# A change to a kernel

A Trainium2 kernel in raw Bass. Each change is traced through the code before it is run; then its result is given, and at the end why.

## The inputs

From the reference program:

~~~python
kernel_name = 'mk_decoder_postln_d1_seqx_r4_19af16'
~~~

The reference program's inputs, by name, type and shape:

~~~text
x: float32 [32, 128, 256]
ctx_2048: float32 [32, 128, 512]
mask_BxS2_fk1: float32 [32, 128]
L0_attn_Wq: float32 [256, 256]
L0_attn_Wk: float32 [256, 256]
L0_attn_Wv: float32 [256, 256]
L0_attn_conv_q: float32 [256, 4]
L0_attn_conv_k: float32 [256, 4]
L0_attn_conv_v: float32 [256, 4]
L0_attn_Wb: float32 [256, 4]
L0_attn_fir_s: float32 [256, 3]
L0_attn_fir_m: float32 [256, 15]
L0_attn_fir_l: float32 [256, 64]
L0_attn_gW1: float32 [5376, 512]
L0_attn_gb1: float32 [512]
L0_attn_gW2: float32 [512, 20]
L0_attn_gb2: float32 [20]
L0_attn_log_tau: float32 [4]
L0_attn_eps_logit: float32 [4, 5]
L0_attn_norm_w: float32 [64]
L0_attn_Wo: float32 [256, 256]
L0_xattn_W_src: float32 [512, 512]
L0_xattn_b_src: float32 [512]
L0_xattn_W_tgt: float32 [256, 256]
L0_xattn_b_tgt: float32 [256]
L0_xattn_W_out: float32 [256, 512]
L0_xattn_b_out: float32 [256]
L0_ffn_w_router: float32 [8, 256]
L0_ffn_wg: float32 [8, 256, 352]
L0_ffn_wu: float32 [8, 256, 352]
L0_ffn_wd: float32 [8, 352, 256]
L0_ffn_wg_s: float32 [256, 352]
L0_ffn_wu_s: float32 [256, 352]
L0_ffn_wd_s: float32 [352, 256]
~~~

## The kernel

This version passes the check below. Parts that the changes do not touch are left out, as marked.

~~~python
import math
import concourse.bass as bass
from concourse import mybir
from contextlib import ExitStack, contextmanager
B, L, D = 32, 128, 256
H, DV = 4, 64
NP = 5
TAPS = 4
FIRS = (3, 15, 64)
CTX = 512
XH, XD = 8, 32
GH = 512
NE, EH = 8, 352
KD = D // 128
BLK = 512
BB = BLK // L
NBLK = B * L // BLK
CB = 32
NC = L // CB
# ... lines 20 to 24 left out
HT = -(-EH // 128)
HR = [min(128, EH - 128 * t) for t in range(HT)]
# ... lines 27 to 32 left out
HK = DV // FC
# ... lines 34 to 60 left out
def staged_pair_loop(eng, count, *stages):
    most = max(lag for _, lag in stages)
    fill = most + most % 2 + 2
    def turn(n):
        for step, lag in stages:
            if 0 <= n - lag < count:
                step((n - lag) // 2, (n - lag) % 2)
    for n in range(fill):
        turn(n)
    with eng.Fori(fill // 2, count // 2) as j:
        for u in range(2):
            for step, lag in stages:
                step(j + (u - lag) // 2, (u - lag) % 2)
    for n in range(count, count + most):
        turn(n)
def overlapped_pairs(eng, count, *steps):
    pairs = count // 2
    first = min(lag for _, _, lag in steps)
    last = max(lag for _, _, lag in steps)
    def turn(j):
        for step, u, lag in steps:
            if 0 <= j - lag < pairs:
# ... lines 83 to 85 left out
    with eng.Fori(last + 1, pairs + first) as j:
        for step, u, lag in steps:
            step(j - lag, u)
    for j in range(pairs + first, pairs + last):
# ... lines 90 to 92 left out
def is_early(j, u, count):
    return isinstance(j, int) and 2 * j + u < count
# ... lines 95 to 97 left out
    def signal(name):
        taken.append(nc.alloc_semaphore(name))
        return taken[-1]
# ... lines 101 to 117 left out
def build_constants(nc, M):
    with signals(nc) as signal, ExitStack() as ctx:
# ... lines 120 to 129 left out
        def _(sp):
# ... lines 131 to 133 left out
            sp.dma_start(norm_w[0:DV, :], M.norm_w_dram).then_inc(loaded, 16)
            sp.dma_start(norm_w[DV:128, :], M.norm_w_dram).then_inc(loaded, 16)
# ... lines 136 to 180 left out
def project(nc, M):
# ... lines 182 to 184 left out
    with signals(nc) as signal, ExitStack() as ctx:
        def sb(name, shape):
            return ctx.enter_context(nc.sbuf_tensor(name, shape, fp32))
# ... lines 188 to 201 left out
        GPART = DV // NBLK
        gsum = sb("gate_rows", [80, GPART, GH])
        gpart = sb("gate_part", [80, 2, GPART, GH])
        psum = ctx.enter_context(nc.psum_tensor("proj_psum", [128, 8, BLK], fp32))
# ... lines 206 to 233 left out
        def _(sp):
# ... lines 235 to 239 left out
            def load_x(j, u):
# ... lines 241 to 247 left out
            pair_loop(sp, NBLK, load_x)
        @block.tensor
        def _(pe):
# ... lines 251 to 259 left out
            def derived(j, u):
# ... lines 261 to 264 left out
                for q in range(BB):
                    tok = slice(q * L, q * L + L)
# ... lines 267 to 274 left out
                for g in range(BB // 2):
                    pe.wait_ge(v_kept, 2 * n + g)
                    for q in (2 * g, 2 * g + 1):
                        for t in range(KD):
                            at = (q % 2) * D + t * 128
                            mm = pe.transpose(psum[:, V_BANK, at:at + 128],
# ... lines 281 to 283 left out
                    for q in (2 * g, 2 * g + 1):
                        for h in range(H):
                            rows = slice((h % 2) * DV, (h % 2) * DV + DV)
                            at = (2 * (q % 2) + h // 2) * L
                            kT = qkv[rows, u, KD + h // 2, q * L:q * L + L]
                            mm = pe.matmul(psum[:, G_BANK + h % 2, at:at + L], kT, kT, start=True, stop=True)
# ... lines 290 to 294 left out
        def _(act):
# ... lines 296 to 329 left out
            def store_qk(j, u):
                act.wait_ge(silu_done, NT * (2 * j + u) + 2 * KD)
                for i, dst in enumerate((M.qT_dram, M.kT_dram)):
                    act.dma_start(dst[:, bass.ds((2 * j + u) * BLK, BLK)].rearrange("(k p) n -> p k n", p=128),
                                  qkv[:, u, KD * i:KD * i + KD, :]).then_inc(qk_stored[u], 16)
            def store_decays(j, u):
                n = 2 * j + u
                act.wait_ge(nd_done, BB * (n + 1))
                for c in range(NC):
                    rows = slice(c * CB, c * CB + CB)
                    act.dma_start(M.nd_dram[bass.ds(BB * n, BB), :, rows, :].rearrange("b h t c -> t (b h) c"),
                                  ndG[rows, u, :, :, rows].rearrange("t b h c -> t (b h) c")).then_inc(nd_stored[u], 16)
                act.dma_start(M.ndg_dram[bass.ds(BB * n, BB)].rearrange("b t n -> t b n"),
                              ndG[:, u, :, :, :].rearrange("t b h c -> t b (h c)")).then_inc(nd_stored[u], 16)
            staged_pair_loop(act, NBLK, (convolved, 0), (store_qk, 0), (small, 1), (store_decays, 2))
            for u in range(2):
                act.wait_ge(qk_stored[u], 32 * (NBLK // 2))
                act.wait_ge(nd_stored[u], 16 * (NC + 1) * (NBLK // 2))
        @block.vector
        def _(dve):
            dve.memset(headsel[:, :], 0.0).then_inc(taps_step, 1)
            dve.wait_ge(taps_step, 1)
            dve.memset(headsel[0:DV, 0:1], 1.0)
            dve.memset(headsel[DV:128, 1:2], 1.0).then_inc(sel_set, 1)
# ... lines 354 to 372 left out
            def decays(j, u):
# ... lines 374 to 395 left out
                dve.wait_ge(nd_stored[u], 16 * (NC + 1) * j)
# ... lines 397 to 437 left out
def invert_and_filter(nc, M):
    NFIR = len(FIRS)
    with signals(nc) as signal, ExitStack() as ctx:
        def sb(name, shape):
            return ctx.enter_context(nc.sbuf_tensor(name, shape, fp32))
        def sem(name):
            return signal(name)
        nd = sb("neg_decay_blocks", [128, NC, CB, CB])
        inv = sb("inverses", [128, NC, CB, CB])
        prod = sb("products", [128, 2, 2, (CB - 1) * (CB - 1)])
        toep = sb("toep", [REACH, 2, NFIR, QUART, TC])
        window = sb("window", [REACH, 2, NQ, B, FC])
        psum = ctx.enter_context(nc.psum_tensor("fir_psum", [128, 2, FC, NQ * B], fp32))
# ... lines 451 to 457 left out
        blank = sem("window_blank")
# ... lines 459 to 464 left out
        def _(sp):
            sp.dma_start(nd[:, :, :, :], M.nd_dram.rearrange("b h (c i) j -> (b h) c i j", i=CB)).then_inc(nd_in, 16)
            sp.wait_ge(blank, 2)
# ... lines 468 to 485 left out
                                 M.value[first:last, chunk, :, :].rearrange("p k b c -> p (k b c)")).then_inc(window_in[u], 16)
            load_window(0, 0)
            load(0, 0)
            load_window(0, 1)
            load(0, 1)
            with sp.Fori(1, NFC // 2) as j:
                for u in range(2):
                    load_window(j, u)
                    load(j, u)
            for g in range(2):
                sp.wait_ge(inv_row[g], CB - 1)
            sp.dma_start(M.inv_dram.rearrange("b h (c i) j -> (b h) c i j", i=CB), inv[:, :, :, :]).then_inc(inv_stored, 16)
            sp.wait_ge(inv_stored, 16)
        @block.gpsimd
        def _(pool):
            pool.memset(toep[:, :, :, :, :], 0.0).then_inc(blank, 1)
            pool.memset(window[:, :, :, :, :], 0.0).then_inc(blank, 1)
        @block.tensor
        def _(pe):
            def filters(j, u):
                n = 2 * j + u
                pe.wait_ge(window_in[u], 16 * NQ * (j + 1))
                pe.wait_ge(fir_kept[u], PIECES * j)
                for w in range(2):
                    pe.wait_ge(toep_in[w], 32 * (n + 1))
                    for c in range(TC):
                        mm = pe.matmul(psum[0:NFIR * QUART, u, TC * w + c, :], toep[:, w, :, :, c].rearrange("p f t -> p (f t)"),
                                       window[:, u, :, :, TC * w + c].rearrange("p q b -> p (q b)"), start=True, stop=True)
                    mm.then_inc(half_done[w], 1)
            pair_loop(pe, NFC, filters)
        @block.scalar
        def _(act):
            def keep(j, u):
                n = 2 * j + u
                act.wait_ge(half_done[1], n + 1)
                for q in range(NQ):
                    for f in range(NFIR):
                        act.activation(M.filtered[q * QUART:(q + 1) * QUART, f, bass.ds(n, 1), :, :].rearrange("p k b c -> p (k b) c"),
                                       psum[f * QUART:(f + 1) * QUART, u, :, q * B:(q + 1) * B].rearrange("p c b -> p b c"),
                                       ACT.Copy).then_inc(fir_kept[u], 1)
            pair_loop(act, NFC, keep)
        @block.vector
        def _(dve):
            dve.memset(inv[:, :, :, :], 0.0).then_inc(inv_set, 1)
            dve.wait_ge(inv_set, 1)
            for c in range(NC):
                ins = dve.memset(inv[:, c, :, :].rearrange("p k i -> p (k i)")[:, 0:CB * CB:CB + 1], 1.0)
            ins.then_inc(inv_set, 1)
            dve.wait_ge(inv_set, 2)
            dve.wait_ge(nd_in, 16)
            for i in range(1, CB):
                for g in range(2):
                    blocks = slice(2 * g, 2 * g + 2)
                    if i > 1:
                        dve.wait_ge(inv_row[g], i - 1)
                    p = prod[:, g, :, 0:i * i].rearrange("p c (k j) -> p c k j", j=i)
                    dve.tensor_tensor(p, inv[:, blocks, 0:i, 0:i], wide(nd[:, blocks, i, 0:i], [128, 2, i, i], 2),
                                      ALU.mult).then_inc(inv_mul[g], 1)
                for g in range(2):
                    blocks = slice(2 * g, 2 * g + 2)
                    dve.wait_ge(inv_mul[g], i)
                    p = prod[:, g, :, 0:i * i].rearrange("p c (k j) -> p c k j", j=i)
                    dve.tensor_reduce(inv[:, blocks, 0:i, i], p, AX.X, ALU.add).then_inc(inv_row[g], 1)
def mix_paths(nc, M):
    P, W, PW = 2, DV * H, 2 * DV * H
    PAIRS = B // P
    with signals(nc) as signal, ExitStack() as ctx:
        def sb(name, shape):
            return ctx.enter_context(nc.sbuf_tensor(name, shape, fp32))
        qT = sb("qT_tiles", [128, KD, P * L])
        kT = sb("kT_tiles", [128, KD, P * L])
        xT = sb("xT_tiles", [128, KD, P * L])
# ... lines 558 to 564 stand in the diff
        sq = sb("path_squares", [128, P, NP, D])
        stat = sb("path_stats", [128, 2, P, NP * H, 4])
        statT = sb("path_statsT", [80, P * L])
        hid = sb("gate_hiddenT", [128, GH // 128, P * L])
        lg = sb("gate_logits", [128, P, H, NP])
        ex = sb("gate_exps", [128, P, NP, H])
        hsum = sb("gate_sums", [128, 4, P, H])
        mean_sq = sb("mixed_mean_squares", [128, 2, P * H])
        mix_r = sb("mixed_inverse_norms", [128, P * H])
        own = sb("own_weighted_value", [128, P, D])
        mixed = sb("mixed", [128, P, D])
        mixT = sb("mixedT", [128, KD, P * L])
        y = sb("residual", [128, P, D])
        bn = sb("ln_stats", [128, P, 6])
        mv = sb("ln_mean_var", [128, P, 2])
        ln_r = sb("ln_inverse_std", [128, P])
        ln_s = sb("ln_shift", [128, P])
        gw1x = sb("gate_w1_x", [128, KD, GH])
        carrier = sb("carrier", [128, 1])
        psum = ctx.enter_context(nc.psum_tensor("mix_psum", [128, 8, 512], fp32))
        EVEN, ODD, CROSS, SOLVE, GATE, TAIL = 0, 1, 2, 4, 5, 7
# ... lines 586 to 592 stand in the diff
        cross_mm = signal("cross_mm")
        rows_mm = signal("solution_rows_mm")
        solved_mm = signal("delta_mm")
        masked = signal("scores_masked")
        cross_kept = signal("cross_kept")
        row_kept = signal("solution_rows_kept")
        rhs_made = signal("rhs_made")
        delta_kept = signal("delta_kept")
        delta_squared = signal("delta_squared")
        paths_squared = signal("paths_squared")
        ssq_made = signal("squares_summed")
        norms_made = signal("norms_made")
        statsT_mm = signal("statsT_mm")
        statT_kept = signal("statT_kept")
        hidden_x_mm = signal("hidden_x_mm")
        hidden_mm = signal("hidden_mm")
        gelu_done = signal("gelu_done")
        logits_mm = signal("logits_mm")
        logits_step = signal("logits_step")
        shifted = signal("logits_shifted")
        exps_done = signal("exps_done")
        probs_step = signal("probs_step")
        probs_done = signal("probs_done")
        own_weighted = signal("own_paths_weighted")
        weighted = signal("paths_weighted")
        mix_step = signal("mix_step")
        mix_summed = signal("mix_summed")
        mix_squared = signal("mix_squared")
        norm_step = signal("mix_norm_step")
        mean_made = signal("mix_mean_squares_made")
        mix_power = signal("mix_power_done")
        mix_scaled = signal("mix_scaled")
        mixT_mm = signal("mixT_mm")
        mixT_kept = signal("mixT_kept")
        output_mm = signal("output_mm")
        ln_step = signal("ln_step")
        residual_kept = signal("residual_kept")
        var_made = signal("ln_var_made")
        ln_power = signal("ln_power_done")
        shift_made = signal("ln_shift_made")
        x1_done = signal("x1_done")
        block = ctx.enter_context(nc.Block())
        def pairs(j, u):
            return bass.ds(P * (2 * j + u), P)
        def tile(j, u, t):
            return P * (2 * j + u) + t
        @block.sync
# ... lines 640 to 657 stand in the diff
                sp.dma_start(xT[:, :, :], M.xT_dram[:, cols].rearrange("(k p) n -> p k n", p=128)).then_inc(gate_in, 16)
            def load_x(j, u):
# ... lines 660 to 670 stand in the diff
                        rows = slice((h % 2) * DV, (h % 2) * DV + DV)
                        at = (2 * t + h // 2) * L
                        cols = slice(t * L, t * L + L)
                        mm = pe.matmul(psum[:, EVEN + h % 2, at:at + L], kT[rows, h // 2, cols], qT[rows, h // 2, cols],
                                       start=True, stop=True)
# ... lines 676 to 681 stand in the diff
                for t in range(P):
                    for h in range(H):
                        at = h * (L - CB)
                        mm = pe.matmul(psum[0:L - CB, CROSS + t, at:at + L - CB], nd[:, t, h, 0:L - CB],
                                       inv[:, t, h, CB:L], start=True, stop=True)
                mm.then_inc(cross_mm, 1)
            def solve_rows(c):
                rows = slice(c * CB, c * CB + CB)
# ... lines 690 to 696 stand in the diff
                    pe.wait_ge(row_kept, NC * i + c)
# ... lines 698 to 704 stand in the diff
            def delta_rows(j, u):
                i = 2 * j + u
                pe.wait_ge(row_kept, NC * (i + 1))
                pe.wait_ge(masked, i + 1)
                for t in range(P):
                    for h in range(H):
                        at = t * W + h * DV
                        mm = pe.matmul(psum[:, DELTA, at:at + DV], att[:, t, h, :], xs[:, u, at:at + DV], start=True, stop=True)
                mm.then_inc(solved_mm, 1)
            def statsT(j, u):
                i = 2 * j + u
                pe.wait_ge(norms_made, i + 1)
                for t in range(P):
                    mm = pe.transpose(psum[0:80, STATT, t * L:t * L + L], stat[:, u, t, :, :].rearrange("p a s -> p (a s)"),
                                      M.ident[:, :])
                mm.then_inc(statsT_mm, 1)
            def hidden_x(m):
                def step(j, u):
                    i = 2 * j + u
                    if m == 0:
                        pe.wait_ge(gate_in, 16 * (i + 1))
                    if m == 0 and not is_early(j, u, 1):
                        pe.wait_ge(gelu_done, 2 * i - 1)
                    if m == 2:
                        pe.wait_ge(gelu_done, 2 * i)
                    at = (m % 2) * P * L
                    for k in range(KD):
                        mm = pe.matmul(psum[:, GATE + m // 2, at:at + P * L], gw1x[:, k, m * 128:m * 128 + 128], xT[:, k, :],
                                       start=(m % 2 == 0 and k == 0), stop=False)
                    mm.then_inc(hidden_x_mm, 1)
                return step
            def hidden_stats(g):
                def step(j, u):
                    i = 2 * j + u
                    if g == 0:
                        pe.wait_ge(statT_kept, i + 1)
                    for m in (2 * g, 2 * g + 1):
                        at = (m % 2) * P * L
                        mm = pe.matmul(psum[:, GATE + g, at:at + P * L], M.gw1s[:, m * 128:m * 128 + 128], statT[:, :],
                                       start=False, stop=(m % 2 == 1))
                    mm.then_inc(hidden_mm, 1)
                return step
            def logits(j, u):
                i = 2 * j + u
                pe.wait_ge(gelu_done, 2 * (i + 1))
                for t in range(P):
                    for m in range(GH // 128):
                        mm = pe.matmul(psum[:, LOGITS, t * H * NP:t * H * NP + H * NP], hid[:, m, t * L:t * L + L],
                                       M.gw2[:, m, :], start=(m == 0), stop=(m == GH // 128 - 1))
                mm.then_inc(logits_mm, 1)
            def mixedT(j, u):
                i = 2 * j + u
                pe.wait_ge(mix_scaled, i + 1)
                pe.wait_ge(residual_kept, i)
                for t in range(P):
                    for k in range(KD):
                        at = k * P * L + t * L
                        mm = pe.transpose(psum[:, TAIL, at:at + L], mixed[:, t, k * 128:k * 128 + 128], M.ident[:, :])
                mm.then_inc(mixT_mm, 1)
            def output(j, u):
                i = 2 * j + u
                pe.wait_ge(mixT_kept, i + 1)
                for t in range(P):
                    for k in range(KD):
                        mm = pe.matmul(psum[:, TAIL, t * D:t * D + D], mixT[:, k, t * L:t * L + L], M.wo[:, k, :],
                                       start=(k == 0), stop=(k == KD - 1))
                mm.then_inc(output_mm, 1)
            pe.wait_ge(gw1x_in, 16)
            staged_pair_loop(pe, PAIRS, (hidden_x(2), 2), (output, 4), (statsT, 2), (solve_rows(2), 1), (hidden_x(3), 2),
                             (hidden_stats(0), 2), (hidden_stats(1), 2), (solve_rows(3), 1), (logits, 2), (hidden_x(0), 1),
                             (delta_rows, 1), (solve_rows(0), 0), (hidden_x(1), 1), (cross_blocks, 0), (scores, 0),
                             (mixedT, 3), (solve_rows(1), 0))
        @block.scalar
        def _(act):
            def square_delta(j, u):
                i = 2 * j + u
                act.wait_ge(delta_kept, i + 1)
                act.activation(sq[:, :, 3, :], delta[:, u, :, :], ACT.Square).then_inc(delta_squared, 1)
# ... lines 783 to 792 stand in the diff
            def keep_rows(c):
                rows = slice(c * CB, c * CB + CB)
                def step(j, u):
                    i = 2 * j + u
                    act.wait_ge(rows_mm, NC * i + c + 1)
                    act.activation(xs[rows, u, :], psum[rows, SOLVE, :], ACT.Copy).then_inc(row_kept, 1)
                return step
            def square_paths(j, u):
                i = 2 * j + u
                act.wait_ge(ssq_made, i)
                for t in range(P):
                    act.activation(sq[:, t, 0:3, :].rearrange("p f (k c) -> p (f k) c", c=FC),
                                   filtered_tile(M, tile(j, u, t)), ACT.Square)
                act.activation(sq[:, :, 4, :].rearrange("p b (k c) -> p b k c", c=FC),
                               M.value[:, :, pairs(j, u), :].rearrange("p k b c -> p b k c"), ACT.Square).then_inc(paths_squared, 1)
            def norms(j, u):
                i = 2 * j + u
                act.wait_ge(ssq_made, i + 1)
                act.activation(stat[:, u, :, :, 3], stat[:, u, :, :, 1], ACT.Sqrt).then_inc(norms_made, 1)
            def copy_stats(j, u):
                i = 2 * j + u
                act.wait_ge(statsT_mm, i + 1)
                act.wait_ge(hidden_mm, 2 * i)
                act.activation(statT[:, :], psum[0:80, STATT, 0:P * L], ACT.Copy).then_inc(statT_kept, 1)
            def gelu(g):
                def step(j, u):
                    i = 2 * j + u
                    act.wait_ge(hidden_mm, 2 * i + g + 1)
                    act.wait_ge(logits_mm, i)
                    for m in (2 * g, 2 * g + 1):
                        at = (m % 2) * P * L
                        a = act.activation(hid[:, m, :], psum[:, GATE + g, at:at + P * L], ACT.Gelu, bias=M.gb1[:, m:m + 1])
                    a.then_inc(gelu_done, 1)
                return step
            def exps(j, u):
                i = 2 * j + u
                act.wait_ge(shifted, i + 1)
                act.wait_ge(weighted, i)
                act.activation(ex[:, :, :, :].rearrange("p b f h -> p b h f"), lg[:, :, :, :], ACT.Exp).then_inc(exps_done, 1)
            def square_mix(j, u):
                i = 2 * j + u
                act.wait_ge(mix_summed, i + 1)
                act.wait_ge(x1_done, i)
                act.activation(y[:, :, :], mixed[:, :, :], ACT.Square).then_inc(mix_squared, 1)
            def copy_mixed(j, u):
                i = 2 * j + u
                act.wait_ge(mixT_mm, i + 1)
                act.wait_ge(output_mm, i)
                act.activation(mixT[:, :, :].rearrange("p k t -> p (k t)"), psum[:, TAIL, :], ACT.Copy).then_inc(mixT_kept, 1)
            def normalize(j, u):
                i = 2 * j + u
                act.wait_ge(shift_made, i + 1)
                for t in range(P):
                    a = act.activation(value_tile(M, tile(j, u, t)), chunks(y[:, t, :]), ACT.Identity, scale=ln_r[:, t:t + 1],
                                       bias=ln_s[:, t:t + 1])
                a.then_inc(x1_done, 1)
            act.wait_ge(blank, 2)
            staged_pair_loop(act, PAIRS, (normalize, 5), (square_mix, 4), (exps, 3), (square_paths, 2), (square_delta, 2),
                             (keep_rows(0), 1), (keep_cross, 1), (copy_mixed, 4), (norms, 2), (keep_rows(1), 1),
                             (copy_stats, 2), (keep_rows(2), 1), (gelu(0), 2), (gelu(1), 2), (keep_rows(3), 1))
        @block.vector
        def _(dve):
            def heads(ap):
                return ap.rearrange("p (h d) -> p h d", d=DV)
            def mask_scores(j, u):
                i = 2 * j + u
                dve.wait_ge(scores_mm, i + 1)
                dve.wait_ge(solved_mm, i)
                dve.tensor_tensor(att[:, :, :, :].rearrange("p u (a b) t -> p b (u a) t", b=2),
                                  psum[:, EVEN:ODD + 1, :].rearrange("p b (a t) -> p b a t", t=L),
                                  wide(wide(M.causal[:, :], [128, 2 * P, L], 1), [128, 2, 2 * P, L], 1),
                                  ALU.mult).then_inc(masked, 1)
            def scale_delta(j, u):
                i = 2 * j + u
                dve.wait_ge(solved_mm, i + 1)
                if not is_early(j, u, 2):
                    dve.wait_ge(mix_summed, i - 1)
                dve.tensor_tensor(heads(delta[:, u, :, :].rearrange("p b w -> p (b w)")), heads(psum[:, DELTA, :]),
                                  wide(M.rq[:, pairs(j, u), :].rearrange("p b h -> p (b h)"), [128, P * H, DV], 2),
                                  ALU.mult).then_inc(delta_kept, 1)
            def path_sums(t):
                def step(j, u):
                    i = 2 * j + u
                    if not is_early(j, u, 2):
# ... lines 877 to 882 left out
            def delta_sums(j, u):
                i = 2 * j + u
                dve.wait_ge(delta_kept, i + 1)
                for s, mag in ((0, False), (2, True)):
                    dve.tensor_reduce(stat[:, u, :, 12:16, s], delta[:, u, :, :].rearrange("p b (h d) -> p b h d", d=DV),
                                      AX.X, ALU.add, apply_absolute_value=mag)
            def square_sums(j, u):
# ... lines 890 to 892 left out
                dve.tensor_reduce(stat[:, u, :, :, 1], sq[:, :, :, :].rearrange("p b f (h d) -> p b (f h) d", d=DV),
# ... lines 894 to 902 left out
                                  wide(wide(M.inv_tau[:, :], [128, H, NP], 2), [128, P, H, NP], 1),
                                  ALU.mult).then_inc(logits_step, 1)
                dve.wait_ge(logits_step, 3 * i + 2)
                dve.tensor_reduce(hsum[:, 0, :, :], lg[:, :, :, :], AX.X, ALU.max).then_inc(logits_step, 1)
                dve.wait_ge(logits_step, 3 * i + 3)
                dve.tensor_tensor(lg[:, :, :, :], lg[:, :, :, :], wide(hsum[:, 0, :, :], [128, P, H, NP], 3),
                                  ALU.subtract).then_inc(shifted, 1)
            def probabilities(j, u):
                i = 2 * j + u
                dve.wait_ge(exps_done, i + 1)
                dve.tensor_reduce(hsum[:, 1, :, :], ex[:, :, :, :].rearrange("p b f h -> p b h f"), AX.X, ALU.add).then_inc(probs_step, 1)
                dve.wait_ge(probs_step, 4 * i + 1)
                dve.reciprocal(hsum[:, 2, :, :], hsum[:, 1, :, :]).then_inc(probs_step, 1)
                dve.wait_ge(probs_step, 4 * i + 2)
                dve.tensor_tensor(hsum[:, 3, :, :], hsum[:, 2, :, :], wide(M.keep[:, :], [128, P, H], 1),
                                  ALU.mult).then_inc(probs_step, 1)
                dve.wait_ge(probs_step, 4 * i + 3)
                dve.tensor_tensor(ex[:, :, :, :], ex[:, :, :, :], wide(hsum[:, 3, :, :], [128, P, NP, H], 2),
                                  ALU.mult).then_inc(probs_step, 1)
                dve.wait_ge(probs_step, 4 * i + 4)
                dve.tensor_tensor(ex[:, :, :, :], ex[:, :, :, :],
                                  wide(M.floor[:, :, :].rearrange("p h f -> p f h"), [128, P, NP, H], 1),
                                  ALU.add).then_inc(probs_done, 1)
            def sum_paths(j, u):
                i = 2 * j + u
                dve.wait_ge(weighted, i + 1)
                dve.wait_ge(mixT_mm, i)
                for t in range(P):
                    ins = dve.tensor_reduce(chunks(mixed[:, t, :]),
                                            M.filtered[:, :, :, bass.ds(tile(j, u, t), 1), :].rearrange("p f k b c -> p k (b c) f"),
                                            AX.X, ALU.add)
                ins.then_inc(mix_step, 1)
                dve.wait_ge(mix_step, i + 1)
                dve.tensor_tensor(mixed[:, :, :], mixed[:, :, :], delta[:, u, :, :], ALU.add).then_inc(mix_summed, 1)
            def mix_norm(j, u):
                i = 2 * j + u
                dve.wait_ge(mix_squared, i + 1)
                dve.tensor_reduce(mean_sq[:, 0, :], heads(y[:, :, :].rearrange("p b w -> p (b w)")), AX.X,
                                  ALU.add).then_inc(norm_step, 1)
                dve.wait_ge(norm_step, i + 1)
                dve.tensor_scalar(mean_sq[:, 1, :], mean_sq[:, 0, :], 1.0 / DV, 1e-5, ALU.mult, ALU.add).then_inc(mean_made, 1)
            def scale_mix(j, u):
                i = 2 * j + u
                dve.wait_ge(mix_power, i + 1)
                own = heads(mixed[:, :, :].rearrange("p b w -> p (b w)"))
                dve.tensor_tensor(own, own, wide(mix_r[:, :], [128, P * H, DV], 2), ALU.mult).then_inc(mix_scaled, 1)
            def residual(j, u):
                i = 2 * j + u
                dve.wait_ge(output_mm, i + 1)
                dve.wait_ge(x_in, 16 * (i + 1))
                dve.tensor_tensor(y[:, :, :].rearrange("p b w -> p (b w)"), psum[:, TAIL, :],
                                  x[:, :, :].rearrange("p b w -> p (b w)"), ALU.add).then_inc(residual_kept, 1)
                dve.wait_ge(residual_kept, i + 1)
                for t in range(P):
                    ins = dve.bn_stats(bn[:, t, :], y[:, t, :])
                ins.then_inc(ln_step, 1)
                dve.wait_ge(ln_step, 2 * i + 1)
                dve.memset(carrier[:, :], 0.0)
                for t in range(P):
                    ins = dve.bn_aggr(mv[:, t, :], bn[:, t, :])
                ins.then_inc(ln_step, 1)
                dve.wait_ge(ln_step, 2 * i + 2)
                dve.tensor_scalar(mv[:, :, 1], mv[:, :, 1], 1e-5, None, ALU.add).then_inc(var_made, 1)
            def ln_shift(j, u):
                i = 2 * j + u
                dve.wait_ge(ln_power, i + 1)
                dve.wait_ge(x1_done, i)
                dve.scalar_tensor_tensor(out=ln_s[:, :], in0=mv[:, :, 0], scalar=-1.0, in1=ln_r[:, :], op0=ALU.mult,
                                         op1=ALU.mult).then_inc(shift_made, 1)
            staged_pair_loop(dve, PAIRS, (probabilities, 3), (scale_delta, 2), (scale_mix, 4), (delta_sums, 2),
                             (square_sums, 2), (path_sums(0), 1), (residual, 4), (mask_scores, 1), (ln_shift, 4),
# ... lines 974 to 980 stand in the diff
                if not is_early(j, u, 2):
                    pool.wait_ge(solved_mm, i - 1)
                for t in range(P):
                    n = tile(j, u, t)
                    ins = pool.tensor_tensor(xs[:, u, t * W:t * W + W].rearrange("p (h k c) -> p h k c", k=HK, c=FC), value_heads(M, n),
                                             over_chunks(M.beta_r[:, bass.ds(n, 1), :].rearrange("p b h -> p (b h)"), H),
                                             ALU.mult)
                ins.then_inc(rhs_made, 1)
            def weight(j, u):
                i = 2 * j + u
                pool.wait_ge(probs_done, i + 1)
                for t in range(P):
                    n = tile(j, u, t)
                    def prob(f0, nf):
                        return over_chunks(ex[:, t, f0:f0 + nf, :].rearrange("p f h -> p (f h)"), nf * H)
                    def split(ap):
                        return ap.rearrange("p (h k c) -> p h k c", k=HK, c=FC)
                    for out, paths, f0, nf in ((split(delta[:, u, t, :]), split(delta[:, u, t, :]), 3, 1),
                                               (split(own[:, t, :]), value_heads(M, n), 4, 1),
                                               (filtered_heads(M, n), filtered_heads(M, n), 0, 3)):
                        ins = pool.tensor_tensor(out, paths, prob(f0, nf), ALU.mult)
                ins.then_inc(own_weighted, 1)
                pool.wait_ge(own_weighted, i + 1)
                pool.tensor_tensor(delta[:, u, :, :], delta[:, u, :, :], own[:, :, :], ALU.add).then_inc(weighted, 1)
            def mix_inverse(j, u):
                i = 2 * j + u
                pool.wait_ge(mean_made, i + 1)
                pool.wait_ge(mix_scaled, i)
                pool.tensor_tensor(mix_r[:, :], mean_sq[:, 1, :], M.minus_half[:, 0:1].broadcast_to([128, P * H]),
                                   ALU.pow).then_inc(mix_power, 1)
            def ln_inverse(j, u):
                i = 2 * j + u
                pool.wait_ge(var_made, i + 1)
                pool.wait_ge(x1_done, i)
                pool.tensor_tensor(ln_r[:, :], mv[:, :, 1], M.minus_half[:, 0:1].broadcast_to([128, P]), ALU.pow
                                   ).then_inc(ln_power, 1)
            staged_pair_loop(pool, PAIRS, (make_rhs, 0), (weight, 3), (ln_inverse, 4), (mix_inverse, 3))
def attend(nc, M):
    SCALE = 1.0 / math.sqrt(XD)
    NK = CTX // 128
    with signals(nc) as signal, ExitStack() as ctx:
        def sb(name, shape):
            return ctx.enter_context(nc.sbuf_tensor(name, shape, fp32))
        def pair(name):
            return [signal(f"{name}{u}") for u in range(2)]
        w_src = sb("w_src", [128, NK, 2 * D])
        w_tgt = sb("w_tgt", [128, KD, D])
        w_out = sb("w_out", [128, 2 * KD, D])
        w_router = sb("w_router", [128, KD, NE])
        b_key = sb("b_key", [128, KD])
        b_tgt = sb("b_tgt", [128, KD])
        b_val = sb("b_val", [128, D])
        b_out = sb("b_out", [128, D])
        cT = sb("ctxT_tile", [128, 2, NK, L])
        mrow = sb("mask_row", [128, 2, L])
        mcol = sb("mask_col", [128, 2, 1])
        shut = sb("mask_shut", [128, 2, L])
        x1 = sb("x1_tile", [128, 2, D])
        x1b = sb("x1_plus_bias", [128, 2, D])
        x1T = sb("x1T_tile", [128, 2, KD, L])
        keyT = sb("keyT", [128, 2, KD, L])
        qryT = sb("queryT", [128, 2, KD, L])
        vraw = sb("value_raw", [128, 2, D])
        val = sb("value_ones", [128, 2, XH, XD + 1])
        sc = sb("scores", [128, 2, XH, L])
        scT = sb("scoresT", [128, 2, XH, L])
        mx = sb("score_max", [128, 2, XH])
        den = sb("softmax_den", [128, 2, XH])
        upd = sb("update", [128, 2, D])
        updT = sb("updateT", [128, 2, KD, L])
        y = sb("residual2", [128, 2, D])
# ... lines 1052 to 1058 left out
        psum = ctx.enter_context(nc.psum_tensor("attend_psum", [128, 2, 2, 512], fp32))
# ... lines 1060 to 1072 left out
        scores_mm = pair("scores_mm")
# ... lines 1074 to 1122 left out
        def _(pe):
# ... lines 1124 to 1151 left out
            def scores(j, u):
                pe.wait_ge(queries_kept[u], j + 1)
                pe.wait_ge(scores_ev[1 - u], j + u)
                for h in range(XH):
                    rows = slice((h % 4) * XD, (h % 4) * XD + XD)
                    at = (h // 4) * 2 * L
                    mm = pe.matmul(spsum[:, h % 4, at:at + L], qryT[rows, u, h // 4, :],
                                   keyT[rows, u, h // 4, :], start=True, stop=True)
                mm.then_inc(scores_mm[u], 1)
# ... lines 1161 to 1264 left out
        def _(dve):
# ... lines 1266 to 1271 left out
            def keep_keys(j, u):
                dve.wait_ge(front_mm[u], NF * j + 1)
                dve.wait_ge(scores_mm[u], j)
# ... lines 1275 to 1292 left out
            def scale_scores(j, u):
                dve.wait_ge(scores_mm[u], j + 1)
# ... lines 1295 to 1355 left out
class SharedExpert:
    GATE, UP, DOWN = 0, 1, 4
    def __init__(self, nc, M, signal, ctx, name, first):
        def sb(what, shape):
            return ctx.enter_context(nc.sbuf_tensor(f"{name}_{what}", shape, fp32))
        self.M, self.first = M, first
# ... lines 1362 to 1364 left out
        self.psum = ctx.enter_context(nc.psum_tensor(f"{name}_psum", [128, 6, BLK], fp32))
# ... lines 1366 to 1371 left out
    def load(self, sp, i):
        if i >= 2:
            sp.wait_ge(self.chunk_mm, HT * (i - 1))
        at = (self.first + i) * BLK
        sp.dma_start(self.x2T[:, i % 2, :, :], self.M.x2T_dram[:, at:at + BLK].rearrange("(k p) n -> p k n", p=128)
                     ).then_inc(self.x2T_in[i % 2], 16)
    def chunk(self, pe, i, t):
        c, rows = HT * i + t, slice(0, HR[t])
# ... lines 1380 to 1383 left out
        for bank, w in ((self.GATE, self.M.wg), (self.UP, self.M.wu)):
            for k in range(KD):
                mm = pe.matmul(self.psum[rows, 2 * (c % 2) + bank, :], w[:, NE, k, t * 128:t * 128 + HR[t]],
                               self.x2T[:, i % 2, k, :], start=(k == 0), stop=(k == KD - 1))
        mm.then_inc(self.chunk_mm, 1)
    def silu(self, act, i, t):
        c, rows = HT * i + t, slice(0, HR[t])
# ... lines 1391 to 1393 left out
        act.activation(self.gate[rows, c % 2, :], self.psum[rows, 2 * (c % 2) + self.GATE, :], ACT.Silu
                       ).then_inc(self.silu_done, 1)
    def hidden(self, dve, i, t):
        c, rows = HT * i + t, slice(0, HR[t])
# ... lines 1398 to 1400 left out
        dve.tensor_tensor(self.hidT[rows, i % 2, t, :], self.psum[rows, 2 * (c % 2) + self.UP, :],
                          self.gate[rows, c % 2, :], ALU.mult).then_inc(self.hid_done, 1)
    def down(self, pe, i):
        pe.wait_ge(self.hid_done, HT * (i + 1))
        for g in range(2):
            if i >= 1:
                pe.wait_ge(self.base_done, 2 * i + g - 1)
            for q in (2 * g, 2 * g + 1):
                at = (q % 2) * D
                for t in range(HT):
                    mm = pe.matmul(self.psum[:, self.DOWN + g, at:at + D], self.hidT[0:HR[t], i % 2, t, q * L:q * L + L],
# ... lines 1412 to 1420 left out
        def sb(name, shape, dt=fp32):
            return ctx.enter_context(nc.sbuf_tensor(name, shape, dt))
        share = SharedExpert(nc, M, signal, ctx, "early", 0)
        ones = sb("ones", [128, 128])
        before = sb("before", [128, 128])
# ... lines 1426 to 1599 left out
def experts(nc, M):
    with signals(nc) as signal, ExitStack() as ctx:
        def sb(name, shape):
            return ctx.enter_context(nc.sbuf_tensor(name, shape, fp32))
        def pair(name):
            return [signal(f"{name}{u}") for u in range(2)]
        rows = sb("unit_rows", [128, 2, D])
# ... lines 1607 to 1611 left out
        psum = ctx.enter_context(nc.psum_tensor("unit_psum", [128, 2, 4, 512], fp32))
        TURN, GATE, UP, DOWN = range(4)
# ... lines 1614 to 1626 left out
        def _(sp):
            def load(j, u):
                sp.wait_ge(turned[u], j)
                sp.dma_start(rows[:, u, :], M.rows_dram[bass.ds((2 * j + u) * L, L), :]).then_inc(rows_in[u], 16)
            pair_loop(sp, SLOT_TILES, load)
        @block.tensor
        def _(pe):
# ... lines 1634 to 1638 left out
            def turn_rows(j, u):
                pe.wait_ge(rows_in[u], 16 * (j + 1))
                pe.wait_ge(hidT_done[u], j)
                for k in range(KD):
                    mm = pe.transpose(psum[:, u, TURN, k * L:k * L + L], rows[:, u, k * 128:k * 128 + 128], M.ident[:, :])
# ... lines 1644 to 1667 left out
            staged_pair_loop(pe, SLOT_TILES, (choose("down"), 3), (choose("gate_up"), 1), (down, 3), (turn_hidden, 2),
                             (gate_up, 1), (turn_rows, 0))
        @block.scalar
        def _(act):
# ... lines 1672 to 1690 left out
            staged_pair_loop(act, SLOT_TILES, (copy_hidden, 2), (silu, 1), (copy_rows, 0), (store, 3))
# ... lines 1692 to 1694 left out
        def _(dve):
# ... lines 1696 to 1703 left out
            staged_pair_loop(dve, SLOT_TILES, (multiply, 1), (copy_out, 2))
def combine(nc, M, out):
    NBUF = 8
    G = 4
    LATE = SHARED - EARLY
    with signals(nc) as signal, ExitStack() as ctx:
        def sb(name, shape):
            return ctx.enter_context(nc.sbuf_tensor(name, shape, fp32))
# ... lines 1712 to 1737 left out
        def _(pool):
            def power(q):
                cols = slice(G * q, G * q + G)
                pool.wait_ge(var_done, q + 1)
                pool.tensor_tensor(rstd[:, cols], var[:, cols], M.minus_half[:, 0:1].broadcast_to([128, G]), ALU.pow
# ... lines 1743 to 1771 left out
        def _(dve):
# ... lines 1773 to 1787 left out
            def ask_power(q):
                cols = slice(G * q, G * q + G)
                dve.tensor_scalar(var[:, cols], mv[:, cols, 1], 1e-5, None, ALU.add).then_inc(var_done, 1)
            def shifts(q):
                cols = slice(G * q, G * q + G)
                dve.wait_ge(rstd_done, q + 1)
                dve.scalar_tensor_tensor(out=shift[:, cols], in0=mv[:, cols, 0], scalar=-1.0, in1=rstd[:, cols],
# ... lines 1795 to 1823 left out
        def sb(name, shape, dt=fp32):
            return ctx.enter_context(nc.sbuf_tensor(name, shape, dt))
        M.value = sb("value", [128, NFC, B, FC])
        M.ident = sb("ident", [128, 128])
        M.minus_half = sb("minus_half", [128, 1])
# ... lines 1829 to 1851 left out
        M.logits = sb("router_logits", [128, B, NE])
        M.weight = sb("expert_weight", [128, B, 2])
        M.place = sb("row_of_token", [128, 2, B], mybir.dt.uint32)
        M.expert_of = sb("expert_of_unit", [128, SLOT_TILES], mybir.dt.uint32)
        M.x2 = sb("x2", [128, B, D])
        M.wg = sb("wg", [128, NE + 1, KD, EH])
        M.wu = sb("wu", [128, NE + 1, KD, EH])
        M.wd = sb("wd", [128, NE + 1, HT, D])
        attend(nc, M)
        M.base = M.value[:, :, :, :].rearrange("p k b c -> p (k b c)").rearrange("p (b d) -> p b d", d=D)
# ... lines 1862 to 1864 left out
def kernel(**inputs):
# ... lines 1866 to 1879 left out
    stat_scale = np.array([[1 / DV], [1 / DV], [1 / DV], [1.0]] * (H * NP), np.float32)
    arrays = dict(
# ... lines 1882 to 1884 left out
        fir=fir, gw1=f["attn_gW1"], gw1s=f["attn_gW1"][D:].reshape(H * NP * 4, DV, GH),
        gb1=f["attn_gb1"].reshape(GH // 128, 128).T, gw2=f["attn_gW2"], gb2=f["attn_gb2"],
        log_tau=f["attn_log_tau"], eps_logit=f["attn_eps_logit"],
        norm_w=f["attn_norm_w"].reshape(DV, 1), wo=f["attn_Wo"], stat_scale=stat_scale,
# ... lines 1889 to 1894 left out
    M = Memory()
# ... lines 1896 to 1901 left out
    M.x_dram, M.xT_dram, M.ctxT_dram, M.mask_dram = ap["x"], ap["xT"], ap["ctxT"], ap["mask"]
    M.mask_col_dram, M.b_key_dram = ap["mask_col"], ap["b_key"]
    M.wq_dram, M.wk_dram, M.wv_dram, M.wb_dram = ap["wq"], ap["wk"], ap["wv"], ap["wb"]
    M.conv_q_dram, M.conv_k_dram, M.conv_v_dram = ap["conv_q"], ap["conv_k"], ap["conv_v"]
    M.fir_dram, M.gw1_dram, M.gw1s_dram, M.gb1_dram = ap["fir"], ap["gw1"], ap["gw1s"], ap["gb1"]
    M.gw2_dram, M.gb2_dram, M.log_tau, M.eps_logit = ap["gw2"], ap["gb2"], ap["log_tau"], ap["eps_logit"]
    M.norm_w_dram, M.wo_dram, M.stat_scale_dram = ap["norm_w"], ap["wo"], ap["stat_scale"]
    M.w_srcT_dram, M.b_src_dram, M.w_tgtT_dram, M.b_tgt_dram = ap["w_srcT"], ap["b_src"], ap["w_tgtT"], ap["b_tgt"]
    M.w_outT_dram, M.b_out_dram, M.w_routerT_dram = ap["w_outT"], ap["b_out"], ap["w_routerT"]
    M.wg_dram, M.wu_dram, M.wd_dram = ap["wg"], ap["wu"], ap["wd"]
    M.wg_s_dram, M.wu_s_dram, M.wd_s_dram = ap["wg_s"], ap["wu_s"], ap["wd_s"]
    M.qT_dram = nc.dram_tensor("qT", [D, tokens], fp32).ap()
    M.kT_dram = nc.dram_tensor("kT", [D, tokens], fp32).ap()
    M.nd_dram = nc.dram_tensor("nd", [B, H, L, CB], fp32).ap()
    M.ndg_dram = nc.dram_tensor("ndg", [B, L, H * L], fp32).ap()
    M.inv_dram = nc.dram_tensor("inv", [B, H, L, CB], fp32).ap()
    M.x2T_dram = nc.dram_tensor("x2T", [D, tokens], fp32).ap()
    M.rows_dram = nc.dram_tensor("rows", [SLOT_TILES * L, D], fp32).ap()
    M.outs_dram = nc.dram_tensor("outs", [SLOT_TILES * L, D], fp32).ap()
# ... lines 1921 to 1924 left out
~~~

## The check

Each version is built for the chip and then run in the instruction-level simulator with its race detector on. The run must end, and the outputs must be finite and agree with the reference within bounds. A version can fail by a data race, a semaphore race, a deadlock, NaN or inf, wrong values, a read of memory that it has not written, or a refusal by the build. The simulator fills memory that was never written with NaN and refuses most reads of bytes that still belong to an earlier tile.

## Change 1, to the kernel above

~~~diff
--- before.py
+++ after.py
@@ -558,7 +558,7 @@
         x = sb("x_tiles", [128, P, D])
         nd = sb("neg_decay_gram", [128, P, H, L])
         inv = sb("inv_tiles", [128, P, H, L])
-        solver = sb("solver_blocks", [128, P, H, L])
+        solver = sb("solver_blocks", [128, 2, P, H, L])
         att = sb("causal_scores", [128, P, H, L])
         xs = sb("beta_r_v_to_solution", [128, 2, PW])
         delta = sb("delta_path", [128, 2, P, W])
@@ -586,7 +586,9 @@
         DELTA, STATT, LOGITS = EVEN, CROSS, CROSS + 1
         gw1x_in = signal("gate_w1_x_in")
         blank = signal("inverses_blank")
-        solve_in = signal("solve_tiles_in")
+        keys_in = signal("qk_tiles_in")
+        grams_in = signal("gram_tiles_in")
+        solver_in = signal("solver_blocks_in")
         gate_in = signal("gate_tiles_in")
         x_in = signal("x_tiles_in")
         scores_mm = signal("scores_mm")
@@ -640,18 +642,29 @@
         def _(sp):
             sp.dma_start(gw1x[:, :, :], M.gw1_dram[0:D, :].rearrange("(k p) n -> p k n", p=128)).then_inc(gw1x_in, 16)
             sp.wait_ge(blank, 2)
-            def load_solve(j, u):
+            def load_keys(j, u):
                 cols = bass.ds(P * L * (2 * j + u), P * L)
-                sp.wait_ge(rows_mm, NC * (2 * j + u))
-                sp.dma_start(kT[:, :, :], M.kT_dram[:, cols].rearrange("(k p) n -> p k n", p=128)).then_inc(solve_in, 16)
-                sp.dma_start(qT[:, :, :], M.qT_dram[:, cols].rearrange("(k p) n -> p k n", p=128)).then_inc(solve_in, 16)
+                sp.wait_ge(scores_mm, 2 * j + u)
+                sp.dma_start(kT[:, :, :], M.kT_dram[:, cols].rearrange("(k p) n -> p k n", p=128)).then_inc(keys_in, 16)
+                sp.dma_start(qT[:, :, :], M.qT_dram[:, cols].rearrange("(k p) n -> p k n", p=128)).then_inc(keys_in, 16)
+            def inverse_rows(j, u, c):
+                rows = slice(c * CB, c * CB + CB)
+                return M.inv_dram[pairs(j, u), :, rows, :].rearrange("b h t c -> t (b h) c")
+            def load_grams(j, u):
+                sp.wait_ge(cross_mm, 2 * j + u)
                 sp.dma_start(nd[:, :, :, :].rearrange("p b h c -> p b (h c)"),
-                             M.ndg_dram[pairs(j, u)].rearrange("b t n -> t b n")).then_inc(solve_in, 16)
+                             M.ndg_dram[pairs(j, u)].rearrange("b t n -> t b n")).then_inc(grams_in, 16)
                 for c in range(NC):
                     rows = slice(c * CB, c * CB + CB)
-                    for blocks in (inv, solver):
-                        sp.dma_start(blocks[rows, :, :, rows].rearrange("t b h c -> t (b h) c"),
-                                     M.inv_dram[pairs(j, u), :, rows, :].rearrange("b h t c -> t (b h) c")).then_inc(solve_in, 16)
+                    sp.dma_start(inv[rows, :, :, rows].rearrange("t b h c -> t (b h) c"),
+                                 inverse_rows(j, u, c)).then_inc(grams_in, 16)
+            def load_solver(j, u):
+                if not is_early(j, u, 2):
+                    sp.wait_ge(rows_mm, NC * (2 * j + u - 1))
+                for c in range(NC):
+                    rows = slice(c * CB, c * CB + CB)
+                    sp.dma_start(solver[rows, u, :, :, rows].rearrange("t b h c -> t (b h) c"),
+                                 inverse_rows(j, u, c)).then_inc(solver_in, 16)
             def load_gate(j, u):
                 cols = bass.ds(P * L * (2 * j + u), P * L)
                 sp.wait_ge(hidden_x_mm, GH // 128 * (2 * j + u))
@@ -660,11 +673,12 @@
                 cols = bass.ds(P * L * (2 * j + u), P * L)
                 sp.wait_ge(residual_kept, 2 * j + u)
                 sp.dma_start(x[:, :, :], M.x_dram[cols, :].rearrange("(b t) n -> t b n", t=L)).then_inc(x_in, 16)
-            staged_pair_loop(sp, PAIRS, (load_gate, 1), (load_solve, 0), (load_x, 3))
+            staged_pair_loop(sp, PAIRS, (load_gate, 1), (load_solver, 0), (load_keys, 0), (load_grams, 0), (load_x, 3))
         @block.tensor
         def _(pe):
             def scores(j, u):
                 i = 2 * j + u
+                pe.wait_ge(keys_in, 2 * 16 * (i + 1))
                 pe.wait_ge(delta_kept, i)
                 for t in range(P):
                     for h in range(H):
@@ -676,6 +690,7 @@
                 mm.then_inc(scores_mm, 1)
             def cross_blocks(j, u):
                 i = 2 * j + u
+                pe.wait_ge(grams_in, (1 + NC) * 16 * (i + 1))
                 if not is_early(j, u, 2):
                     pe.wait_ge(statT_kept, i - 1)
                     pe.wait_ge(shifted, i - 1)
@@ -690,7 +705,7 @@
                 def step(j, u):
                     i = 2 * j + u
                     if c == 0:
-                        pe.wait_ge(solve_in, (3 + 2 * NC) * 16 * (i + 1))
+                        pe.wait_ge(solver_in, NC * 16 * (i + 1))
                         pe.wait_ge(rhs_made, i + 1)
                     if c == 1:
                         pe.wait_ge(cross_kept, i + 1)
@@ -698,7 +713,7 @@
                     for t in range(P):
                         for h in range(H):
                             at = t * W + h * DV
-                            mm = pe.matmul(psum[rows, SOLVE, at:at + DV], solver[:, t, h, rows], xs[:, u, at:at + DV],
+                            mm = pe.matmul(psum[rows, SOLVE, at:at + DV], solver[:, u, t, h, rows], xs[:, u, at:at + DV],
                                            start=True, stop=True)
                     mm.then_inc(rows_mm, 1)
                 return step
@@ -783,10 +798,11 @@
             def keep_cross(j, u):
                 i = 2 * j + u
                 act.wait_ge(cross_mm, i + 1)
-                act.wait_ge(rows_mm, NC * i)
+                if not is_early(j, u, 2):
+                    act.wait_ge(rows_mm, NC * (i - 1))
                 for c in range(1, NC):
                     rows = slice(0, c * CB)
-                    a = act.activation(solver[rows, :, :, c * CB:c * CB + CB],
+                    a = act.activation(solver[rows, u, :, :, c * CB:c * CB + CB],
                                        psum[rows, CROSS:CROSS + P, 0:H * (L - CB)].rearrange("p b (h c) -> p b h c", h=H)[:, :, :, (c - 1) * CB:c * CB],
                                        ACT.Copy)
                 a.then_inc(cross_kept, 1)
@@ -974,7 +990,7 @@
                              (sum_paths, 3), (path_sums(1), 0), (shift_logits, 2), (mix_norm, 3))
         @block.gpsimd
         def _(pool):
-            pool.memset(solver[:, :, :, :], 0.0).then_inc(blank, 1)
+            pool.memset(solver[:, :, :, :, :], 0.0).then_inc(blank, 1)
             pool.memset(inv[:, :, :, :], 0.0).then_inc(blank, 1)
             def make_rhs(j, u):
                 i = 2 * j + u
~~~

### Trace

1. The diff, hunk by hunk.
 - `solver` gains a leading dimension of 2, going from [128, P, H, L] to [128, 2, P, H, L], which is 4 KiB to 8 KiB per partition.
 - `solve_in` is replaced by `keys_in`, `grams_in` and `solver_in`, each a single semaphore.
 - On SP, `load_solve` splits into `load_keys` (kT, qT), `load_grams` (nd, inv) and `load_solver` (solver[u]).
 - The SP stage list becomes `(load_gate, 1), (load_solver, 0), (load_keys, 0), (load_grams, 0), (load_x, 3)`.
 - On PE, `scores` waits on `keys_in`, `cross_blocks` on `grams_in`, and `solve_rows(0)` on `solver_in`. The solve matmul reads `solver[:, u, t, h, rows]`.
 - On ACT, `keep_cross` writes slot u and waits for NC*(i-1) from i = 2.
 - On Pool, the memset covers both slots.

2. Shapes and space. The memset names five dimensions, as does `pool.memset(toep[:, :, :, :, :], 0.0)`, and its bytes are contiguous. In the other accesses `u` is a Python int, so it drops out and the operands keep their old ranks. The extra 4 KiB per partition cannot be summed against the limit because the M tensors are partly left out; growth is small. Two more semaphores are added against the 256 on the core, of which some are reserved.

3. Initial contents. Which bytes of solver[u] does a matmul read? It reads all 128 partitions of a 32-column block. Zeros come from Pool's memset of both slots, diagonals from `load_solver`, upper blocks from `keep_cross`. SP has `sp.wait_ge(blank, 2)` and ACT has `act.wait_ge(blank, 2)`. Slot 1 is therefore written before its first read, provided the load waits hold.

4. Keys. `load_keys(i)` waits `scores_mm >= i` and issues two DMAs, 32 counts. `scores(i)` waits `keys_in >= 32(i+1)`. For i = 1 the load cannot issue until scores(0) is complete, and scores(0) already required 32. So only one tile's DMAs are in flight on `keys_in`. kT and qT are read only by `scores` in the printed lines. This pair closes on `sp.wait_ge(scores_mm, 2 * j + u)`.

5. Grams. `load_grams(i)` issues 1 + 4 = 5 DMAs, 80 counts. `cross_blocks(i)` waits `(1 + NC) * 16 * (i + 1)` = 80(i+1). The next load waits `cross_mm >= i+1`, whose matmuls follow that wait. nd and inv are read only by `cross_blocks`. Counts agree and tiles do not overlap in flight.

6. Slot reuse of solver. load_solver(2) into slot 0 waits `rows_mm >= 4*(2-1)` = 4, so all four solve_rows of tile 0 are finished. For i = 10 the wait is 36, which is tiles 0 to 8. `keep_cross(10)` also waits for 36. Both are enough for the readers of slot i % 2. The load writes diagonal blocks and `keep_cross` writes blocks strictly above them, so these two never share bytes.

7. The arithmetic of `solver_in`. Each `load_solver` issues NC = 4 DMAs, 64 counts, and `solve_rows(0)` waits 64(i+1). The semaphore is not split by u, while the buffer is. Can two tiles be in flight on it at once? SP runs by hand, with largest lag 3, so fill = 3 + 1 + 2 = 6 and turns 0 to 5 are static:
 - Turn 0: load_gate is out of range. load_solver(0) has `is_early` true, so no wait, and issues 4 DMAs. load_keys(0) waits scores_mm >= 0 and load_grams(0) waits cross_mm >= 0, both already true.
 - Turn 1: load_gate(0) waits hidden_x_mm >= 0, already true. load_solver(1): `if not is_early(j, u, 2)` is false for 2*0+1 = 1, so no wait. It issues 4 more DMAs. Only then does load_keys(1) wait for scores_mm >= 1.
 Nothing between the two groups holds SP for the first group's landing. Eight DMAs may be outstanding on `solver_in`, worth 128 counts.

8. What PE does with that. solve_rows(0) of tile 0 waits `solver_in >= 64`, then reads solver[:, 0, t, h, 0:32] as weights. The Trainium skill's DMA page on the increment by 16 says each SDMA engine posts its own +1 and that two DMAs in flight sharing one semaphore let early completions of the later one fill the count of the earlier. It also says one issuing queue gives no FIFO completion. So 64 can be, for example, 60 counts from tile 0 and 4 from tile 1, with part of slot 0's diagonals not landed. The stale bytes would be the memset's zeros, not NaN.

9. Could another PE wait before that read close the gap? In PE's turn 0 the list order puts `(solve_rows(0), 0)` ahead of `cross_blocks` and `scores`. Before it stand only gw1x_in, `rhs_made >= 1` and whatever lines 690 to 696 print around it; `rhs_made` is Pool's and says nothing of these DMAs. Later solve_rows(1..3) of tile 0 have only cross_kept and row_kept waits of their own. The ambiguity is open.

10. Does it also exist in the steady state? SP's turn i begins with load_gate(i-1), waiting hidden_x_mm >= 4(i-1). At i = 2 that is 4, reached by hidden_x(3) of tile 0 in PE's turn 2, after PE's turn 1 passed solve_rows(0) of tile 1 and its wait for 128. For a middle i = 10 the count 36 comes from PE's turn 10, after the wait for solver_in 640 in turn 9. So from load_solver(2) on, the previous tile is known to have landed. The overlap is confined to tiles 0 and 1, but it is always reachable there.

11. Deadlock. PE's turn i needs gate_in for tile i-1 from SP's turn i; that load needs hidden_x(3)(i-2), which precedes hidden_x(0)(i-1) in PE's list. load_solver(i), load_keys(i) and load_grams(i) need only PE's turn i-1. load_x(i-3) needs residual(i-4), fed by `output` second in PE's turn i, and x for it was loaded in SP's turn i-1. No cycle appears.

12. Bank reuse. CROSS is rewritten by cross_blocks(i) after solve_rows(1)(i-1) waited `cross_kept >= i`, so ACT's read is over. `scores` still waits delta_kept before rewriting EVEN, which DELTA shares. These hold without the removed waits.

13. Weighing. Keys, grams, slot reuse and progress hold. The fault is the single `solver_in` under a two-deep buffer: the wait for 64 in tile 0 can be met by increments of load_solver(1). The race detector should report this as a semaphore race, since the wait's meaning depends on which DMAs complete; a report as a data race on solver slot 0 is the lesser alternative, and wrong values are less likely. The forecast is a semaphore race at the start of mix_paths.

Verdict before the run: it fails with a semaphore race (chance of passing: 8 in 100).

### Result

The version failed with a semaphore race.

~~~text
SemaphoreRace: SP (I-2587) increments semaphore 104:solver_blocks_in from 64 to 80 and is not ordered after PE (I-2818)'s wait for it >= 64, which can be met by SP (I-2572) (incremented it to 16), SP (I-2573) (incremented it to 32), SP (I-2574) (incremented it to 48), SP (I-2575) (incremented it to 64) and also by SP (I-2573) (incremented it to 32), SP (I-2574) (incremented it to 48), SP (I-2575) (incremented it to 64) and this update: on hardware the wait may pass after either.
~~~

## Trying a fix

Step 7 found it: SP I-2572 to I-2575 are the four DMAs of `load_solver(0)`, I-2587 (64 to 80) is the first of `load_solver(1)`, and PE I-2818 is tile 0's wait for 64. Each slot needs its own semaphore, counted by `j`.

~~~diff
--- before.py
+++ after.py
@@ -589,5 +589,5 @@
         keys_in = signal("qk_tiles_in")
         grams_in = signal("gram_tiles_in")
-        solver_in = signal("solver_blocks_in")
+        solver_in = [signal(f"solver_blocks_in{u}") for u in range(2)]
         gate_in = signal("gate_tiles_in")
         x_in = signal("x_tiles_in")
@@ -665,5 +665,5 @@
                     rows = slice(c * CB, c * CB + CB)
                     sp.dma_start(solver[rows, u, :, :, rows].rearrange("t b h c -> t (b h) c"),
-                                 inverse_rows(j, u, c)).then_inc(solver_in, 16)
+                                 inverse_rows(j, u, c)).then_inc(solver_in[u], 16)
             def load_gate(j, u):
                 cols = bass.ds(P * L * (2 * j + u), P * L)
@@ -706,5 +706,5 @@
                     i = 2 * j + u
                     if c == 0:
-                        pe.wait_ge(solver_in, NC * 16 * (i + 1))
+                        pe.wait_ge(solver_in[u], NC * 16 * (j + 1))
                         pe.wait_ge(rhs_made, i + 1)
                     if c == 1:
~~~

Tile 0 and tile 1 now count on different semaphores. The next load on either one waits for `rows_mm` of the tile two before, whose matmuls follow that tile's wait, so only 64 counts are open per semaphore. One semaphore more is taken and no space is added. `u` is a Python int in the loop too. The remaining risk is a second fault that the first one hid, in the dropped waits on `rows_mm`; the printed waits appear to cover them. Chance of passing: 91 in 100.

The patched version passed the check.

The run confirms the cause and the patch: each slot's count now comes only from its own tiles' DMAs, which cures the fault. The three hunks depend on each other and passed together. No wait was added, so both loads may still overlap, at the cost of one more semaphore. `keys_in` and `grams_in` need no such mending, since their reload waits admit one tile at a time. The patched version was not run on a chip.

## Why change 1 failed

A DMA's increment that a wait on other DMAs' increments did not count is safe only if it is ordered after the wait or after the increments that the wait counted; tile 1's solver DMAs were ordered after neither. The Trainium skill's DMA page gives the remedy: one semaphore per in-flight slot.

A chip would be exposed too: the page reports stale partitions from exactly this sharing.

Before the change, `sp.wait_ge(rows_mm, NC * (2 * j + u))` kept one tile's loads in flight.

The trace in hindsight. Steps 7 and 8 decided it: no wait on tile 0's landing between the two four-DMA groups, and 128 counts possible against a wait for 64. The recount also gives fill = 6, thresholds 32, 80 and 64 for tile 0, `rows_mm` at 4 and 36, and the 640 wait in PE's turn 9. Step 10's limit holds: `load_gate(1)` waits for `hidden_x_mm` at 4, reached after PE's wait for 128.

Step 9 treats lines 690 to 696 as unseen, but they stand in the diff, and their waits are those on `solver_in`, `rhs_made` and `cross_kept`. Step 8's split of 60 and 4 is one possible interleaving, not run; the message shows 48 and 16. The pass of the patched version agrees with steps 2, 11 and 12 for the lines it shares.

To carry over. When a DMA-filled buffer is doubled and its reload wait is skipped for the first two tiles, check whether both tiles' DMAs can be in flight on one semaphore; if so, the first tile's threshold can be met by the second tile's increments. Then either give each slot its own semaphore, or order the second tile's DMAs after the first tile's wait or after the landing of the DMAs that it counts.
